# A change to a kernel

A Trainium2 kernel in raw Bass. Each change is traced through the code before it is run; then its result is given, and at the end why.

## The inputs

The reference program's inputs, by name, type and shape:

~~~text
L0_attn_x: float32 [16, 512, 128]
L0_attn_Wq: float32 [128, 128]
L0_attn_bq: float32 [128]
L0_attn_Wk: float32 [128, 128]
L0_attn_bk: float32 [128]
L0_attn_Wv: float32 [128, 128]
L0_attn_bv: float32 [128]
L0_attn_Wo: float32 [128, 128]
L0_attn_bo: float32 [128]
L0_attn_relative_k: float32 [255, 8]
L0_attn_relative_v: float32 [255, 8]
L0_ffn_router_w: float32 [128, 8]
L0_ffn_router_b: float32 [8]
L0_ffn_w1: float32 [8, 128, 256]
L0_ffn_b1: float32 [8, 256]
L0_ffn_w2: float32 [8, 256, 128]
L0_ffn_b2: float32 [8, 128]
L0_ffn_sw1: float32 [2, 128, 256]
L0_ffn_sb1: float32 [2, 256]
L0_ffn_sw2: float32 [2, 256, 128]
L0_ffn_sb2: float32 [2, 128]
~~~

## The kernel

This version passes the check below. Parts that the changes do not touch are left out, as marked.

~~~python
import math
from contextlib import ExitStack
import numpy as np
import concourse.bass as bass
from concourse import mybir
F32 = mybir.dt.float32
F16 = mybir.dt.float16
U32 = mybir.dt.uint32
U8 = mybir.dt.uint8
ALU = mybir.AluOpType
ACT = mybir.ActivationFunctionType
AX_X = mybir.AxisListType.X
P = 128
B, L, D = 16, 512, 128
H, DK = 16, 8
MAX_LEN = 128
NE, NS, HID = 8, 2, 256
EXPERTS = NS + NE
LN_EPS = 1e-5
SCALE = float(np.float32(1.0) / np.sqrt(DK).astype(np.float32))
PAIRS = B // 2
TOK = 2 * L
QT = 4
QUADS = 8
ROWS = QT * QUADS
STEPS = L // ROWS
RT = L // P
TILES = STEPS * QUADS
REL_K = 3 * QT * DK
WIN = L + ROWS - QT
RK_COLS = 2 * L - QT
RV_COLS = (L - ROWS) + L
NT = B * L // P
TPB = L // P
S_BANKS = 4
START = 1
LAG = 2
ACT_EVAC = (0, 1, 2, 4, 5, 6)
DVE_EVAC = (3, 7)
M4, M16, IOTA, M8 = 0, 4, 20, 28
IDENT = 36
CONSTS = IDENT + P
def attention_ffn(nc, x, wq_t, wk_t, wv_t, wo_t, bq, bk, bv, bo, rk_win, rv_win, rw, rb, w1, w2, b2,
                  sw1, sw2, sb2, b1_cols, consts, rel_scratch, out):
    with ExitStack() as ctx:
        def sb(name, shape, dt=F32):
            return ctx.enter_context(nc.sbuf_tensor(name, shape, dt))
        def sem(name):
            return ctx.enter_context(nc.semaphore(name))
        ps = ctx.enter_context(nc.psum_tensor("ps", [P, 8, 512], F32))
# ... lines 51 to 59 left out
        wq_s, wk_s, wv_s, wo_s = (sb(n, [P, D]) for n in ("wq_s", "wk_s", "wv_s", "wo_s"))
        bq_col, bk_col, bks_col = (sb(n, [P, 1]) for n in ("bq_col", "bk_col", "bks_col"))
        bq_row, bv_row, bo_row = (sb(n, [P, D]) for n in ("bq_row", "bv_row", "bo_row"))
        rk3 = sb("rk3", [REL_K, RK_COLS])
        rk_split = sb("rk_split", [REL_K, RK_COLS], F16)
        rw_s = sb("rw_s", [P, NE])
        rb_row = sb("rb_row", [P, NE])
        w1_s = sb("w1_s", [P, EXPERTS, HID])
        w2_s = sb("w2_s", [P, EXPERTS, 2, D])
        b1_s = sb("b1_s", [P, EXPERTS, 2])
        b2_s = sb("b2_s", [EXPERTS, D])
        half_pow = sb("half_pow", [P, 8])
        e_const = sb("e_const", [P, TPB])
        settled = sb("settled", [P, 1])
        stats = sb("stats", [P, 8, 6])
        mv = sb("mv", [P, 8, 2])
# ... lines 76 to 94 left out
        probs_t = sb("probs_t", [P, QUADS, RT, P])
# ... lines 96 to 101 left out
        h_t = q_nat[:].rearrange("p b l c -> p b (l c)")
# ... lines 103 to 107 left out
        e_gap = sb("e_gap", [P, TPB])
        prob2 = sb("prob2", [P, TPB, 2])
        pick = sb("pick", [P, TPB, 2, NE])
        comb = sb("comb", [P, 2, TPB, EXPERTS])
        comb_t = sb("comb_t", [EXPERTS, L])
        acc = sb("acc", [P, 2, TPB, D])
        hid = probs[:, 0:4, :].rearrange("p (e k) c -> p e k c", e=2)
        loaded = sem("loaded")
        setup_dve = sem("setup_dve")
        setup_pool = sem("setup_pool")
        x_landed, q_twice_landed, k_both_landed = sem("x_landed"), sem("q_twice_landed"), sem("k_both_landed")
        x_batch_landed = sem("x_batch_landed")
        var_ready, rstd_ready, xn_ready, xn_tr = sem("var_ready"), sem("rstd_ready"), sem("xn_ready"), sem("xn_tr")
        xn_t_ready, proj_done, hi_ready = sem("xn_t_ready"), sem("proj_done"), sem("hi_ready")
        dve_link, ln_link = sem("dve_link"), sem("ln_link")
# ... lines 123 to 128 left out
        av_v_done, av_r_done, v_red, r_red = sem("av_v_done"), sem("av_r_done"), sem("v_red"), sem("r_red")
        step_link = sem("step_link")
        rel_tr, rel_t_ready, rel_stored = sem("rel_tr"), sem("rel_t_ready"), sem("rel_stored")
        rel_landed, rel_nat_tr, o_ready, wo_done = sem("rel_landed"), sem("rel_nat_tr"), sem("o_ready"), sem("wo_done")
        ffn_link, x1_var, x1_rstd = sem("ffn_link"), sem("x1_var"), sem("x1_rstd")
        hn_ready, hn_tr, h_ready = sem("hn_ready"), sem("hn_tr"), sem("h_ready")
        gate_done, gap_ready, e_gap_ready, comb_ready = sem("gate_done"), sem("gap_ready"), sem("e_gap_ready"), sem("comb_ready")
        comb_tr, comb_t_ready, bias_done, acc_ready = sem("comb_tr"), sem("comb_t_ready"), sem("bias_done"), sem("acc_ready")
        up_done, gelu_done, down_done, y_used = sem("up_done"), sem("gelu_done"), sem("down_done"), sem("y_used")
        final_ready, stored = sem("final_ready"), sem("stored")
        LOADS = 24
        SETUP_DVE = 8
        SETUP_POOL = 3
        counted = (ln_link, x_landed, q_twice_landed, k_both_landed, x_batch_landed, av_r_done, av_v_done, bias_done, comb_ready, comb_t_ready, comb_tr, down_done, dve_link,
                   e_gap_ready, evac_act, evac_dve, exp_done, ffn_link, final_ready, gap_ready, gate_done,
                   gelu_done, h_ready, hi_ready, hn_ready, hn_tr, inv_done, max_done, norm_done,
                   o_ready, operands_ready, proj_done, q_rel_ready, q_rel_tr, q_split_ready, r_red, rel_landed,
                   rel_nat_tr, rel_stored, rel_t_ready, rel_tr, rk_landed, rstd_ready, rv_landed, score_done,
                   stat_ready, stat_rel_ready, step_link, stored, tr_done, up_done, v_red, var_ready,
                   wo_done, x1_rstd, x1_var, xn_ready, xn_t_ready, xn_tr, y_used)
        block = ctx.enter_context(nc.Block())
        def bank_h(bank, n):
            return ps[:, bank, :].bitcast(F16)[:, 0:n]
        @block.sync
        def _(sp):
            for semaphore in counted:
                sp.sem_inc(semaphore, START)
            def load(dst, src):
                sp.dma_start(dst, src).then_inc(loaded, 16)
            x_rows = x.rearrange("(n t p) d -> n p t d", t=8, p=P)
            sp.dma_start(x_pair[:], x_rows[0, :, :, :]).then_inc(x_landed, 16)
            load(const[:], consts)
            for dst, src in ((wq_s, wq_t), (wk_s, wk_t), (wv_s, wv_t), (wo_s, wo_t)):
                load(dst[:], src)
            for dst, src in ((bq_col, bq), (bk_col, bk)):
                load(dst[:], src.rearrange("(p a) -> p a", a=1))
            for dst, src in ((bq_row, bq), (bv_row, bv), (bo_row, bo), (rb_row, rb)):
                load(dst[:], src.partition_broadcast(P))
            for piece in range(3):
                load(rk3[piece * 32:piece * 32 + 32, :], rk_win)
            load(rw_s[:], rw)
            load(w1_s[:, 0:NS, :], sw1.rearrange("e d h -> d e h"))
            load(w1_s[:, NS:, :], w1.rearrange("e d h -> d e h"))
            for k in range(2):
                load(w2_s[:, 0:NS, k, :], sw2[:, k * P:(k + 1) * P, :].rearrange("e h d -> h e d"))
                load(w2_s[:, NS:, k, :], w2[:, k * P:(k + 1) * P, :].rearrange("e h d -> h e d"))
            load(b1_s[:], b1_cols)
            load(b2_s[0:NS, :], sb2)
            load(b2_s[NS:, :], b2)
            def value_window(s, multiplied):
                at = sp.snap(sp.to_reg(ROWS * DK * 4 * s))
                blocks = rv_win.bitcast(U8)[:, bass.ds(at, RT * P * DK * 4)].rearrange("p (t c) -> p t c", t=RT)
                sp.wait_ge(av_r_done, START + multiplied)
                sp.dma_start(rv_step[:].bitcast(U8), blocks[:, :, 0:ROWS * DK * 4]).then_inc(rv_landed, 16)
            def double(pair):
                sp.wait_ge(hi_ready, START + pair * 4 + 2)
                for half in range(2):
                    for copy in range(2):
                        sp.dma_start(q_twice[64 * copy:64 * copy + 64, half, :], q_hi[64 * half:64 * half + 64, :]).then_inc(q_twice_landed, 16)
                sp.wait_ge(hi_ready, START + pair * 4 + 4)
                sp.wait_ge(operands_ready, START + pair * 6 + 4)
                for half in range(2):
                    for piece, keys in enumerate((k_hi, k_lo)):
                        sp.dma_start(k_both[64 * piece:64 * piece + 64, half, :], keys[64 * half:64 * half + 64, :]).then_inc(k_both_landed, 16)
            def pair_windows(pair, ahead):
                with sp.Fori(0, STEPS) as s:
# ... lines 195 to 233 left out
            store(B - 1, 1)
            sp.wait_ge(stored, START + 16 * B)
        @block.gpsimd
        def _(pool):
            nc.gpsimd.memset(half_pow[:], -0.5).then_inc(setup_pool, 1)
            nc.gpsimd.memset(e_const[:], math.e).then_inc(setup_pool, 1)
            nc.gpsimd.memset(comb[:], 1.0 / NS).then_inc(setup_pool, 1)
            pool.wait_ge(setup_pool, SETUP_POOL)
            pool.wait_ge(setup_dve, SETUP_DVE)
            def relative_queries(s):
                quads = q_rel[:, bass.ds(s * QUADS, QUADS), :, :].rearrange("k q g h -> k (q g) h")
                nc.gpsimd.tensor_tensor(
                    stat_rel[:].rearrange("k q g l h -> k (q g) l h"),
                    quads.unsqueeze(2).broadcast_to([REL_K, QUADS * 4, QT, DK]),
                    mask4h[0:REL_K].unsqueeze(1).broadcast_to([REL_K, QUADS * 4, QT, DK]), ALU.mult).then_inc(stat_rel_ready, 1)
            def normalise(done, q):
                pool.wait_ge(inv_done, START + done + q + 1)
                nc.gpsimd.tensor_tensor(probs[:, q, :], probs[:, q, :], inv_sum[:, q:q + 1].broadcast_to([P, L]),
                                        ALU.mult).then_inc(norm_done, 1)
            def deviations(pair):
                pool.wait_ge(var_ready, START + pair + 1)
                nc.gpsimd.tensor_tensor(rstd[:], var_eps[:], half_pow[:], ALU.pow).then_inc(rstd_ready, 1)
            def pair_steps(pair, ahead):
                pool.wait_ge(q_rel_ready, START + (pair + 1) * 4)
                relative_queries(0)
                with pool.Fori(0, STEPS - 1) as s:
                    for q in range(QUADS):
                        if q == 6:
                            pool.wait_ge(score_done, START + pair * TILES + (s + 1) * QUADS)
                            relative_queries(s + 1)
                        normalise(pair * TILES + s * QUADS, q)
                for q in range(QUADS):
                    normalise(pair * TILES + (STEPS - 1) * QUADS, q)
                if ahead:
                    deviations(pair + 1)
            deviations(0)
            with pool.Fori(0, PAIRS - 1) as pair:
                pair_steps(pair, True)
            pair_steps(PAIRS - 1, False)
            def prepare(b):
                pool.wait_ge(x1_var, START + b + 1)
                nc.gpsimd.tensor_tensor(rstd[:, 0:TPB], var_eps[:, 0:TPB], half_pow[:, 0:TPB], ALU.pow).then_inc(x1_rstd, 1)
                pool.wait_ge(gap_ready, START + b + 1)
                nc.gpsimd.tensor_tensor(e_gap[:], e_const[:], gap[:], ALU.pow).then_inc(e_gap_ready, 1)
            with pool.Fori(0, B) as b:
                prepare(b)
        @block.scalar
        def _(act):
            act.wait_ge(loaded, 16 * LOADS)
            act.wait_ge(setup_dve, SETUP_DVE)
            def rows_t(pair):
                for half in range(2):
                    act.wait_ge(xn_tr, START + pair * 2 + half + 1)
                    nc.scalar.activation(xn_t[:, half * L:(half + 1) * L], ps[:, half, :], ACT.Copy).then_inc(xn_t_ready, 1)
            def high_halves(pair, n, hi, bias, bank):
                for b in range(2):
                    act.wait_ge(proj_done, START + pair * 8 + n + b + 1)
                    nc.scalar.activation(hi[:, b * L:(b + 1) * L], ps[:, bank + b, :], ACT.Identity,
                                         bias=bias[:, 0:1]).then_inc(hi_ready, 1)
            def relative_queries(pair, b):
                for half in range(2):
                    n = b * 2 + half
                    act.wait_ge(q_rel_tr, START + pair * 4 + n + 1)
                    nc.scalar.activation(q_rel[:, :, n, :], bank_h(n, 8 * P)[0:REL_K, :].rearrange("k (h q) -> k q h", h=DK),
                                         ACT.Copy).then_inc(q_rel_ready, 1)
            def key_window(pair, s):
                act.wait_ge(score_done, START + pair * TILES + s * QUADS)
                act.dma_start(rk_step[:], rk_split[:, bass.ds(L - ROWS - ROWS * s, WIN)]).then_inc(rk_landed, 16)
            def evacuate(pair, s, q):
                act.wait_ge(tr_done, START + pair * TILES + s * QUADS + q + 1)
                nc.scalar.activation(probs_t[:, q, :, :].rearrange("p r c -> p (r c)"), ps[:, 4 + q % 2, :], ACT.Copy).then_inc(evac_act, 1)
            def exponentials(pair, s, q, first):
                act.wait_ge(max_done, START + pair * TILES + s * QUADS + q + 1)
# ... lines 307 to 310 left out
            def rel_out(pair, s):
                act.wait_ge(rel_tr, START + pair * STEPS + s + 1)
                nc.scalar.activation(rel_t[:, bass.ds(s, 1), :, :].rearrange("p s a c -> p (s a c)"), ps[0:32, 6, 256:512],
                                     ACT.Copy).then_inc(rel_t_ready, 1)
            def step(pair, s, first=False, rel=True):
                for q in range(QUADS):
                    if not first and q in ACT_EVAC:
                        evacuate(pair, s - 1, q)
                    if rel and q == 5:
                        rel_out(pair, s - 2)
                    if q:
                        exponentials(pair, s, q - 1, first)
                exponentials(pair, s, QUADS - 1, first)
            def last_step(pair, ahead):
# ... lines 325 to 333 left out
                            high_halves(pair + 1, 0, q_hi, bq_col, 2)
                        if q == 5:
                            high_halves(pair + 1, 2, k_hi, bks_col, 0)
                if ahead:
                    for b in range(2):
                        relative_queries(pair + 1, b)
                rel_out(pair, STEPS - 1)
            def pair_steps(pair, ahead):
                step(pair, 0, first=True, rel=False)
                key_window(pair, 1)
                act.wait_ge(rel_stored, START + pair * 16)
                step(pair, 1, rel=False)
                key_window(pair, 2)
                with act.Fori(2, STEPS - 1) as s:
                    step(pair, s)
                    key_window(pair, s + 1)
                step(pair, STEPS - 1)
                if ahead:
                    key_window(pair + 1, 0)
                last_step(pair, ahead)
# ... lines 354 to 358 left out
                relative_queries(0, b)
            with act.Fori(0, PAIRS - 1) as pair:
                pair_steps(pair, True)
            pair_steps(PAIRS - 1, False)
            def prepare_h(b, slot):
                act.wait_ge(hn_tr, START + b + 1)
                nc.scalar.activation(h_t[:, slot, :], ps[:, 0, :], ACT.Copy).then_inc(h_ready, 1)
            def batch(b, slot, ahead):
                for e in range(EXPERTS):
                    for k in range(2):
                        act.wait_ge(up_done, START + b * 20 + e * 2 + k + 1)
                        act.wait_ge(down_done, START + b * EXPERTS + max(e - 1, 0))
                        nc.scalar.activation(hid[:, e % 2, k, :], ps[:, 4 + k, :], ACT.Gelu, bias=b1_s[:, e, k:k + 1]).then_inc(gelu_done, 1)
                    if ahead and e == 4:
                        prepare_h(b + 1, 1 - slot)
                    if ahead and e == 9:
                        prepare_weights(b + 1)
            def prepare_weights(b):
                act.wait_ge(comb_tr, START + b + 1)
                nc.scalar.activation(comb_t[:], ps[0:EXPERTS, 1, :], ACT.Copy).then_inc(comb_t_ready, 1)
            prepare_h(0, 0)
            prepare_weights(0)
# ... lines 381 to 386 left out
        def _(dve):
            dve.wait_ge(loaded, 16 * LOADS)
            nc.vector.tensor_copy(mask16h[:], const[:, M16:M16 + H]).then_inc(setup_dve, 1)
            nc.vector.tensor_copy(mask8h[:], const[:, M8:M8 + DK]).then_inc(setup_dve, 1)
            nc.vector.tensor_copy(mask4h[:], m4.unsqueeze(2).broadcast_to([P, QT, DK])).then_inc(setup_dve, 1)
            nc.vector.tensor_copy(identh[:], ident).then_inc(setup_dve, 1)
            nc.vector.tensor_copy(rk_split[:], rk3[:]).then_inc(setup_dve, 1)
            nc.vector.tensor_scalar(wk_s[:], wk_s[:], SCALE, None, ALU.mult).then_inc(setup_dve, 1)
            nc.vector.tensor_scalar(bks_col[:], bk_col[:], SCALE, None, ALU.mult).then_inc(setup_dve, 1)
            dve.wait_ge(setup_dve, 7)
            nc.vector.tensor_tensor(rk_split[32:64, :], rk3[32:64, :], rk_split[32:64, :], ALU.subtract).then_inc(setup_dve, 1)
# ... lines 398 to 400 left out
                def __init__(self, semaphore, before):
                    self.semaphore, self.before, self.n = semaphore, before, 0
                def __call__(self, ins):
                    self.n += 1
                    ins.then_inc(self.semaphore, 1)
                def wait(self):
                    dve.wait_ge(self.semaphore, START + self.before + self.n)
                def settle(self):
                    self.wait()
                    nc.vector.memset(settled[:], 0.0)
            LN_LINKS, SPLIT_LINKS = 9, 4
# ... lines 412 to 448 left out
            def values(pair):
                for b in range(2):
                    dve.wait_ge(proj_done, START + pair * 8 + 7 + b)
                    nc.vector.tensor_tensor(v_s[:, b * 4:b * 4 + 4, :], ps[:, b, :].rearrange("p (t c) -> p t c", t=RT),
                                            bv_row[:].unsqueeze(1).broadcast_to([P, RT, D]), ALU.add).then_inc(operands_ready, 1)
# ... lines 454 to 467 left out
            def evacuate(pair, s, q):
                dve.wait_ge(tr_done, START + pair * TILES + s * QUADS + q + 1)
                nc.vector.tensor_copy(probs_t[:, q, :, :].rearrange("p r c -> p (r c)"), ps[:, 4 + q % 2, :]).then_inc(evac_dve, 1)
            def reciprocal(pair, s, q, first):
                dve.wait_ge(exp_done, START + pair * TILES + s * QUADS + q + 1)
                if not first:
                    dve.wait_ge(norm_done, START + pair * TILES + (s - 1) * QUADS + q + 1)
                nc.vector.reciprocal(inv_sum[:, q:q + 1], row_sum[:, q:q + 1]).then_inc(inv_done, 1)
            STEP_LINKS = 2
            def reduce_products(pair, s):
                link = Links(step_link, (pair * STEPS + s) * STEP_LINKS)
                dve.wait_ge(av_v_done, START + pair * STEPS + s + 1)
                link(nc.vector.tensor_tensor(v_masked[:], ps[:, 6, 0:256].rearrange("p (c h) -> p c h", h=4),
                                             m4.unsqueeze(1).broadcast_to([P, 2 * ROWS, 4]), ALU.mult))
                link.wait()
                for b in range(2):
                    last = nc.vector.tensor_reduce(attn_t[:, bass.ds(pair * TOK + b * L + s * ROWS, ROWS)],
                                                   v_masked[:, b * ROWS:(b + 1) * ROWS, :], op=ALU.add, axis=AX_X)
                last.then_inc(v_red, 1)
                dve.wait_ge(av_r_done, START + pair * STEPS + s + 1)
                link(nc.vector.tensor_tensor(r_masked[:], ps[:, 7, 0:256].rearrange("p (g l h) -> p g l h", l=QT, h=DK),
                                             m4.unsqueeze(1).unsqueeze(3).broadcast_to([P, 8, QT, DK]), ALU.mult))
                link.wait()
                nc.vector.tensor_reduce(rel_o[:].rearrange("p a (g h) -> p (a g) h", h=DK), r_masked[:].rearrange("p g l h -> p g h l"),
                                        op=ALU.add, axis=AX_X).then_inc(r_red, 1)
            def step(pair, s, first=False, more=True):
                for q in range(QUADS):
                    if not first and q in DVE_EVAC:
                        evacuate(pair, s - 1, q)
                    dve.wait_ge(score_done, START + pair * TILES + s * QUADS + q + 1)
                    nc.vector.tensor_reduce(neg_max[:, q:q + 1], ps[:, q % S_BANKS, :], op=ALU.max, axis=AX_X,
                                            negate=True).then_inc(max_done, 1)
                    if q >= LAG:
                        reciprocal(pair, s, q - LAG, first)
                for q in range(QUADS - LAG, QUADS):
                    reciprocal(pair, s, q, first)
                if more:
                    queries(pair, s + 1)
            def first_queries(pair):
                dve.wait_ge(q_twice_landed, START + (pair + 1) * 64)
                queries(pair, 0)
            def last_step(pair, ahead):
# ... lines 510 to 516 left out
                if ahead:
                    split_queries(pair + 1)
                    first_queries(pair + 1)
                reduce_products(pair, STEPS - 1)
                if ahead:
                    values(pair + 1)
            def pair_steps(pair, ahead):
                step(pair, 0, first=True)
                with dve.Fori(1, STEPS - 1) as s:
                    step(pair, s)
                    reduce_products(pair, s - 1)
                step(pair, STEPS - 1, more=False)
                if ahead:
                    variances(pair + 1)
                reduce_products(pair, STEPS - 2)
                last_step(pair, ahead)
# ... lines 533 to 542 left out
            FFN_LINKS = 13
            def prepare_attention(b, link):
                dve.wait_ge(rel_nat_tr, START + b + 1)
                nc.vector.tensor_tensor(o_sum_t, ps[:, 0, :], attn_t[:, bass.ds(b * L, L)], ALU.add).then_inc(o_ready, 1)
            def prepare_residual(b, slot, link):
                dve.wait_ge(wo_done, START + b + 1)
                rows = acc[:, slot, :, :]
                dve.wait_ge(x_batch_landed, START + (b + 1) * 16)
                link(nc.vector.tensor_tensor(xn[:, 0:TPB, :], ps[:, 1, :].rearrange("p (t d) -> p t d", t=TPB), x_batch, ALU.add))
                link.wait()
                link(nc.vector.tensor_tensor(rows, xn[:, 0:TPB, :], bo_row[:].unsqueeze(1).broadcast_to([P, TPB, D]), ALU.add))
                link.wait()
                for t in range(TPB):
                    last = nc.vector.bn_stats(stats[:, t, :], acc[:, slot, t, :])
                link(last)
                link.settle()
                for t in range(TPB):
                    last = nc.vector.bn_aggr(mv[:, t, :], stats[:, t, :])
                link(last)
                link.wait()
                nc.vector.tensor_scalar(var_eps[:, 0:TPB], mv[:, 0:TPB, 1], LN_EPS, None, ALU.add).then_inc(x1_var, 1)
            def prepare_norm(b, slot, link):
                dve.wait_ge(x1_rstd, START + b + 1)
                for t in range(TPB):
                    last = nc.vector.tensor_scalar(xn[:, t, :], acc[:, slot, t, :], mv[:, t, 0:1], rstd[:, t:t + 1],
                                                   ALU.subtract, ALU.mult)
                last.then_inc(hn_ready, 1)
            def prepare_gates(b, link):
                dve.wait_ge(gate_done, START + b + 1)
                link(nc.vector.tensor_tensor(gates[:], ps[:, 2, 0:TPB * NE].rearrange("p (t e) -> p t e", t=TPB),
                                             rb_row[:].unsqueeze(1).broadcast_to([P, TPB, NE]), ALU.add))
                link.settle()
                for t in range(TPB):
                    last = nc.vector.max(top8[:, t, :], gates[:, t, :])
                link(last)
                link.settle()
                for t in range(TPB):
                    last = nc.vector.max_index(top_i[:, t, :], top8[:, t, :], gates[:, t, :])
                link(last)
                link.wait()
                link(nc.vector.tensor_copy(top_f[:], top_i[:, :, 0:2]))
                nc.vector.tensor_tensor(gap[:], top8[:, :, 1], top8[:, :, 0], ALU.subtract).then_inc(gap_ready, 1)
            def prepare_comb(b, slot, link):
                dve.wait_ge(e_gap_ready, START + b + 1)
                link(nc.vector.tensor_scalar(prob2[:, :, 1], e_gap[:], 1.0, None, ALU.add))
                link.wait()
                link(nc.vector.reciprocal(prob2[:, :, 0], prob2[:, :, 1]))
                link.wait()
                link(nc.vector.tensor_tensor(prob2[:, :, 1], prob2[:, :, 0], e_gap[:], ALU.mult))
                link.wait()
                for t in range(TPB):
                    for j in range(2):
                        last = nc.vector.tensor_scalar(pick[:, t, j, :], iota8, top_f[:, t, j:j + 1], prob2[:, t, j:j + 1],
                                                       ALU.is_equal, ALU.mult)
                link(last)
                link.wait()
                nc.vector.tensor_tensor(comb[:, slot, :, NS:], pick[:, :, 0, :], pick[:, :, 1, :], ALU.add).then_inc(comb_ready, 1)
            def prepare_bias(b, slot, link):
                dve.wait_ge(bias_done, START + b + 1)
                link(nc.vector.tensor_tensor(acc[:, slot, :, :], ps[:, 3, :].rearrange("p (t d) -> p t d", t=TPB),
                                             acc[:, slot, :, :], ALU.add))
                link.wait()
            def expert(b, slot, e):
                dve.wait_ge(down_done, START + b * EXPERTS + e + 1)
                for t in range(TPB):
                    last = nc.vector.scalar_tensor_tensor(acc[:, slot, t, :], ps[:, 6 + e % 2, t * D:(t + 1) * D],
                                                          comb[:, slot, t, e:e + 1], acc[:, slot, t, :], ALU.mult, ALU.add)
                last.then_inc(final_ready if e == EXPERTS - 1 else y_used, 1)
                if e < EXPERTS - 1:
                    dve.wait_ge(y_used, START + b * (EXPERTS - 1) + e + 1)
                else:
                    dve.wait_ge(final_ready, START + b + 1)
            def batch(b, slot, ahead):
                link = Links(ffn_link, (b + 1) * FFN_LINKS)
                for e in range(EXPERTS):
                    expert(b, slot, e)
                    if ahead:
                        if e == 0:
                            prepare_attention(b + 1, link)
                        if e == 1:
                            dve.wait_ge(stored, START + (b + 1 - 1) * 16)
                            prepare_residual(b + 1, 1 - slot, link)
                        if e == 2:
                            prepare_norm(b + 1, 1 - slot, link)
                        if e == 5:
                            prepare_gates(b + 1, link)
                        if e == 6:
                            prepare_comb(b + 1, 1 - slot, link)
                        if e == 9:
                            prepare_bias(b + 1, 1 - slot, link)
                assert not ahead or link.n == FFN_LINKS, link.n
            link = Links(ffn_link, 0)
            prepare_attention(0, link)
            prepare_residual(0, 0, link)
            prepare_norm(0, 0, link)
            prepare_gates(0, link)
            prepare_comb(0, 0, link)
            prepare_bias(0, 0, link)
            assert link.n == FFN_LINKS, link.n
            with dve.Fori(0, B // 2 - 1) as i:
                batch(2 * i, 0, True)
                batch(2 * i + 1, 1, True)
# ... lines 645 to 647 left out
        def _(pe):
            pe.wait_ge(loaded, 16 * LOADS)
            pe.wait_ge(setup_dve, SETUP_DVE)
            def rows_t(pair):
# ... lines 652 to 656 left out
            def project(w, bank):
                for b in range(2):
                    nc.tensor.matmul(ps[:, bank + b, :], w[:], xn_t[:, b * L:(b + 1) * L], start=True, stop=True).then_inc(proj_done, 1)
            def project_queries(pair):
                pe.wait_ge(xn_t_ready, START + pair * 2 + 2)
                project(wq_s, 2)
            def project_keys(pair):
                project(wk_s, 0)
# ... lines 665 to 671 left out
            def relative_queries(pair, b):
                if b == 0:
                    pe.wait_ge(operands_ready, START + pair * 6 + 4)
                pe.wait_ge(q_split_ready, START + pair * 4 + b * 2 + 2)
                for half in range(2):
                    for h in range(8):
                        pieces = q_split[:, b, half * 8 + h, :, :, :].rearrange("p a l d -> p (a l d)")
                        last = nc.tensor.transpose(bank_h(b * 2 + half, 8 * P)[0:REL_K, h * P:(h + 1) * P], pieces, identh[:])
                    last.then_inc(q_rel_tr, 1)
# ... lines 681 to 750 left out
            def step(pair, s, first=False, rel=True):
                for q in range(QUADS):
                    if not first:
                        transposes(pair, s - 1, q)
                    if rel and q == 4:
                        rel_transposes(pair, s - 2)
                    scores(pair, s, q, first)
                if not first:
                    value_products(pair, s - 1)
                    relative_products(pair, s - 1)
# ... lines 761 to 787 left out
            def pair_steps(pair, ahead):
                step(pair, 0, first=True, rel=False)
                step(pair, 1, rel=False)
                with pe.Fori(2, STEPS) as s:
                    step(pair, s)
                last_step(pair, ahead)
# ... lines 794 to 799 left out
            project_values(0)
            operands(0)
            with pe.Fori(0, PAIRS - 1) as pair:
                pair_steps(pair, True)
            pair_steps(PAIRS - 1, False)
            pe.wait_ge(rel_t_ready, START + PAIRS * STEPS)
            def prepare_attention(b):
                pe.wait_ge(rel_landed, START + (b + 1) * 16 * TPB)
                for t in range(TPB):
                    last = nc.tensor.transpose(ps[:, 0, t * P:(t + 1) * P], rel_nat[:, t, :, :].rearrange("p h d -> p (h d)"), ident)
                last.then_inc(rel_nat_tr, 1)
            def prepare_output(b):
                pe.wait_ge(o_ready, START + b + 1)
                for t in range(TPB):
                    last = nc.tensor.matmul(ps[:, 1, t * D:(t + 1) * D], o_sum_t[:, t * P:(t + 1) * P], wo_s[:], start=True, stop=True)
                last.then_inc(wo_done, 1)
            def prepare_h(b):
                pe.wait_ge(hn_ready, START + b + 1)
                for t in range(TPB):
                    last = nc.tensor.transpose(ps[:, 0, t * P:(t + 1) * P], xn[:, t, :], ident)
                last.then_inc(hn_tr, 1)
            def prepare_gates(b, slot):
                pe.wait_ge(h_ready, START + b + 1)
                for t in range(TPB):
                    last = nc.tensor.matmul(ps[:, 2, t * NE:(t + 1) * NE], h_t[:, slot, t * P:(t + 1) * P], rw_s[:], start=True, stop=True)
                last.then_inc(gate_done, 1)
            def prepare_comb(b, slot):
                pe.wait_ge(comb_ready, START + b + 1)
                for t in range(TPB):
                    last = nc.tensor.transpose(ps[0:EXPERTS, 1, t * P:(t + 1) * P], comb[:, slot, t, :], ident)
                last.then_inc(comb_tr, 1)
            def prepare_bias(b):
                pe.wait_ge(comb_t_ready, START + b + 1)
                for t in range(TPB):
                    last = nc.tensor.matmul(ps[:, 3, t * D:(t + 1) * D], comb_t[:, t * P:(t + 1) * P], b2_s[:], start=True, stop=True)
                last.then_inc(bias_done, 1)
            def up(b, slot, e):
                for k in range(2):
                    pe.wait_ge(gelu_done, START + b * 20 + (e * 2 + k - 1 if e else 0))
                    nc.tensor.matmul(ps[:, 4 + k, :], w1_s[:, e, k * P:(k + 1) * P], h_t[:, slot, :], start=True, stop=True).then_inc(up_done, 1)
            def down(b, e):
                pe.wait_ge(gelu_done, START + b * 20 + e * 2 + 2)
                if e >= 2:
                    pe.wait_ge(y_used, START + b * (EXPERTS - 1) + e - 1)
                else:
                    pe.wait_ge(final_ready, START + b)
                for t in range(TPB):
                    for k in range(2):
                        last = nc.tensor.matmul(ps[:, 6 + e % 2, t * D:(t + 1) * D], hid[:, e % 2, k, t * P:(t + 1) * P], w2_s[:, e, k, :],
                                                start=k == 0, stop=k == 1)
                last.then_inc(down_done, 1)
            def batch(b, slot, ahead):
                up(b, slot, 0)
                for e in range(EXPERTS):
                    if e + 1 < EXPERTS:
                        up(b, slot, e + 1)
                    down(b, e)
                    if ahead:
                        if e == 0:
                            prepare_attention(b + 1)
                        if e == 1:
                            prepare_output(b + 1)
                        if e == 3:
                            prepare_h(b + 1)
                        if e == 4:
                            prepare_gates(b + 1, 1 - slot)
                        if e == 7:
                            prepare_comb(b + 1, 1 - slot)
                        if e == 9:
                            prepare_bias(b + 1)
            prepare_attention(0)
            prepare_output(0)
            prepare_h(0)
            prepare_gates(0, 0)
            prepare_comb(0, 0)
            prepare_bias(0)
            with pe.Fori(0, B // 2 - 1) as i:
                batch(2 * i, 0, True)
                batch(2 * i + 1, 1, True)
            batch(B - 2, 0, True)
            batch(B - 1, 1, False)
def relative_windows(table_k, table_v):
    n = 2 * MAX_LEN - 1
    def at(apart):
        index = apart + MAX_LEN - 1
        return np.clip(np.where(index < 0, index + n, index), 0, n - 1)
    rows, cols = np.arange(QT)[:, None], np.arange(RK_COLS)[None, :]
    keys = table_k[at(cols - (L - QT) - rows)]
    rk = np.ascontiguousarray(keys.transpose(0, 2, 1).reshape(QT * DK, RK_COLS))
    part, cols = np.arange(P)[:, None], np.arange(RV_COLS)[None, :]
# ... lines 890 to 900 left out
def kernel(**inputs):
# ... lines 902 to 919 left out
    for name, a in arrays.items():
        a = np.ascontiguousarray(a)
        in_map["in_" + name] = a
        args.append(nc.dram_tensor("in_" + name, a.shape, mybir.dt.from_np(a.dtype), kind="ExternalInput").ap())
    args.append(nc.dram_tensor("rel_scratch", (B * H, L * DK), F32, kind="Internal").ap())
    args.append(nc.dram_tensor("out", (B * L, D), F32, kind="ExternalOutput").ap())
# ... lines 926 to 929 left out
~~~

## The check

Each version is built for the chip and then run in the instruction-level simulator with its race detector on. The run must end, and the outputs must be finite and agree with the reference within bounds. A version can fail by a data race, a semaphore race, a deadlock, NaN or inf, wrong values, a read of memory that it has not written, or a refusal by the build. The simulator fills memory that was never written with NaN and refuses most reads of bytes that still belong to an earlier tile.

## Change 1, to the kernel above

~~~diff
--- before.py
+++ after.py
@@ -34,6 +34,9 @@
 TPB = L // P
 S_BANKS = 4
 START = 1
+W_SCALE = 64.0
+LOOK = 2
+SLOTS = 4
 LAG = 2
 ACT_EVAC = (0, 1, 2, 4, 5, 6)
 DVE_EVAC = (3, 7)
@@ -66,6 +69,8 @@
         rb_row = sb("rb_row", [P, NE])
         w1_s = sb("w1_s", [P, EXPERTS, HID])
         w2_s = sb("w2_s", [P, EXPERTS, 2, D])
+        w1_h, w1_l = (sb(n, [P, EXPERTS, HID], F16) for n in ("w1_h", "w1_l"))
+        w2_h, w2_l = (sb(n, [P, EXPERTS, 2, D], F16) for n in ("w2_h", "w2_l"))
         b1_s = sb("b1_s", [P, EXPERTS, 2])
         b2_s = sb("b2_s", [EXPERTS, D])
         half_pow = sb("half_pow", [P, 8])
@@ -111,8 +116,12 @@
         comb = sb("comb", [P, 2, TPB, EXPERTS])
         comb_t = sb("comb_t", [EXPERTS, L])
         acc = sb("acc", [P, 2, TPB, D])
+        h_hi, h_lo = (sb(n, [P, 2, L], F16) for n in ("h_hi", "h_lo"))
+        halves = probs_t[:].rearrange("p q r c -> p (q r c)").bitcast(F16).rearrange("p (a s k c) -> p a s k c", a=2, s=SLOTS, k=2)
+        hid_h, hid_l = halves[:, 0], halves[:, 1]
         hid = probs[:, 0:4, :].rearrange("p (e k) c -> p e k c", e=2)
-        loaded = sem("loaded")
+        loaded, ffn_loaded = sem("loaded"), sem("ffn_loaded")
+        w_high, w_low = sem("w_high"), sem("w_low")
         setup_dve = sem("setup_dve")
         setup_pool = sem("setup_pool")
         x_landed, q_twice_landed, k_both_landed = sem("x_landed"), sem("q_twice_landed"), sem("k_both_landed")
@@ -132,20 +141,23 @@
         rel_landed, rel_nat_tr, o_ready, wo_done = sem("rel_landed"), sem("rel_nat_tr"), sem("o_ready"), sem("wo_done")
         ffn_link, x1_var, x1_rstd = sem("ffn_link"), sem("x1_var"), sem("x1_rstd")
         hn_ready, hn_tr, h_ready = sem("hn_ready"), sem("hn_tr"), sem("h_ready")
+        h_low, hid_high, hid_low = sem("h_low"), sem("hid_high"), sem("hid_low")
         gate_done, gap_ready, e_gap_ready, comb_ready = sem("gate_done"), sem("gap_ready"), sem("e_gap_ready"), sem("comb_ready")
         comb_tr, comb_t_ready, bias_done, acc_ready = sem("comb_tr"), sem("comb_t_ready"), sem("bias_done"), sem("acc_ready")
         up_done, gelu_done, down_done, y_used = sem("up_done"), sem("gelu_done"), sem("down_done"), sem("y_used")
         final_ready, stored = sem("final_ready"), sem("stored")
-        LOADS = 24
+        LOADS = 13
+        FFN_LOADS = 11
         SETUP_DVE = 8
         SETUP_POOL = 3
-        counted = (ln_link, x_landed, q_twice_landed, k_both_landed, x_batch_landed, av_r_done, av_v_done, bias_done, comb_ready, comb_t_ready, comb_tr, down_done, dve_link,
+        counted = (h_low, hid_high, ln_link, x_landed, q_twice_landed, k_both_landed, x_batch_landed, av_r_done, av_v_done, bias_done, comb_ready, comb_t_ready, comb_tr, dve_link,
                    e_gap_ready, evac_act, evac_dve, exp_done, ffn_link, final_ready, gap_ready, gate_done,
                    gelu_done, h_ready, hi_ready, hn_ready, hn_tr, inv_done, max_done, norm_done,
                    o_ready, operands_ready, proj_done, q_rel_ready, q_rel_tr, q_split_ready, r_red, rel_landed,
                    rel_nat_tr, rel_stored, rel_t_ready, rel_tr, rk_landed, rstd_ready, rv_landed, score_done,
                    stat_ready, stat_rel_ready, step_link, stored, tr_done, up_done, v_red, var_ready,
                    wo_done, x1_rstd, x1_var, xn_ready, xn_t_ready, xn_tr, y_used)
+        counted_back = (down_done, hid_low)
         block = ctx.enter_context(nc.Block())
         def bank_h(bank, n):
             return ps[:, bank, :].bitcast(F16)[:, 0:n]
@@ -153,28 +165,33 @@
         def _(sp):
             for semaphore in counted:
                 sp.sem_inc(semaphore, START)
+            for semaphore in counted_back:
+                sp.sem_inc(semaphore, SLOTS)
             def load(dst, src):
                 sp.dma_start(dst, src).then_inc(loaded, 16)
+            def load_ffn(dst, src):
+                sp.dma_start(dst, src).then_inc(ffn_loaded, 16)
             x_rows = x.rearrange("(n t p) d -> n p t d", t=8, p=P)
             sp.dma_start(x_pair[:], x_rows[0, :, :, :]).then_inc(x_landed, 16)
             load(const[:], consts)
-            for dst, src in ((wq_s, wq_t), (wk_s, wk_t), (wv_s, wv_t), (wo_s, wo_t)):
+            for piece in range(3):
+                load(rk3[piece * 32:piece * 32 + 32, :], rk_win)
+            for dst, src in ((wq_s, wq_t), (wk_s, wk_t), (wv_s, wv_t)):
                 load(dst[:], src)
             for dst, src in ((bq_col, bq), (bk_col, bk)):
                 load(dst[:], src.rearrange("(p a) -> p a", a=1))
             for dst, src in ((bq_row, bq), (bv_row, bv), (bo_row, bo), (rb_row, rb)):
                 load(dst[:], src.partition_broadcast(P))
-            for piece in range(3):
-                load(rk3[piece * 32:piece * 32 + 32, :], rk_win)
-            load(rw_s[:], rw)
-            load(w1_s[:, 0:NS, :], sw1.rearrange("e d h -> d e h"))
-            load(w1_s[:, NS:, :], w1.rearrange("e d h -> d e h"))
+            load_ffn(wo_s[:], wo_t)
+            load_ffn(rw_s[:], rw)
+            load_ffn(w1_s[:, 0:NS, :], sw1.rearrange("e d h -> d e h"))
+            load_ffn(w1_s[:, NS:, :], w1.rearrange("e d h -> d e h"))
             for k in range(2):
-                load(w2_s[:, 0:NS, k, :], sw2[:, k * P:(k + 1) * P, :].rearrange("e h d -> h e d"))
-                load(w2_s[:, NS:, k, :], w2[:, k * P:(k + 1) * P, :].rearrange("e h d -> h e d"))
-            load(b1_s[:], b1_cols)
-            load(b2_s[0:NS, :], sb2)
-            load(b2_s[NS:, :], b2)
+                load_ffn(w2_s[:, 0:NS, k, :], sw2[:, k * P:(k + 1) * P, :].rearrange("e h d -> h e d"))
+                load_ffn(w2_s[:, NS:, k, :], w2[:, k * P:(k + 1) * P, :].rearrange("e h d -> h e d"))
+            load_ffn(b1_s[:], b1_cols)
+            load_ffn(b2_s[0:NS, :], sb2)
+            load_ffn(b2_s[NS:, :], b2)
             def value_window(s, multiplied):
                 at = sp.snap(sp.to_reg(ROWS * DK * 4 * s))
                 blocks = rv_win.bitcast(U8)[:, bass.ds(at, RT * P * DK * 4)].rearrange("p (t c) -> p t c", t=RT)
@@ -237,7 +254,7 @@
         def _(pool):
             nc.gpsimd.memset(half_pow[:], -0.5).then_inc(setup_pool, 1)
             nc.gpsimd.memset(e_const[:], math.e).then_inc(setup_pool, 1)
-            nc.gpsimd.memset(comb[:], 1.0 / NS).then_inc(setup_pool, 1)
+            nc.gpsimd.memset(comb[:], 1.0 / NS / W_SCALE).then_inc(setup_pool, 1)
             pool.wait_ge(setup_pool, SETUP_POOL)
             pool.wait_ge(setup_dve, SETUP_DVE)
             def relative_queries(s):
@@ -270,13 +287,31 @@
             with pool.Fori(0, PAIRS - 1) as pair:
                 pair_steps(pair, True)
             pair_steps(PAIRS - 1, False)
-            def prepare(b):
+            def deviations_after(b):
                 pool.wait_ge(x1_var, START + b + 1)
                 nc.gpsimd.tensor_tensor(rstd[:, 0:TPB], var_eps[:, 0:TPB], half_pow[:, 0:TPB], ALU.pow).then_inc(x1_rstd, 1)
+            def gate_exponentials(b):
                 pool.wait_ge(gap_ready, START + b + 1)
                 nc.gpsimd.tensor_tensor(e_gap[:], e_const[:], gap[:], ALU.pow).then_inc(e_gap_ready, 1)
-            with pool.Fori(0, B) as b:
-                prepare(b)
+            def low_rows(b, slot, e):
+                pool.wait_ge(hid_high, START + b * EXPERTS + e + 1)
+                n = slot * EXPERTS + e
+                nc.gpsimd.tensor_tensor(hid_l[:, n % SLOTS, :, :], hid[:, n % 2, :, :], hid_h[:, n % SLOTS, :, :],
+                                        ALU.subtract).then_inc(hid_low, 1)
+            def batch(b, slot, ahead):
+                for e in range(EXPERTS):
+                    low_rows(b, slot, e)
+                    if ahead and e == 2:
+                        deviations_after(b + 1)
+                    if ahead and e == 6:
+                        gate_exponentials(b + 1)
+            deviations_after(0)
+            gate_exponentials(0)
+            with pool.Fori(0, B // 2 - 1) as i:
+                batch(2 * i, 0, True)
+                batch(2 * i + 1, 1, True)
+            batch(B - 2, 0, True)
+            batch(B - 1, 1, False)
         @block.scalar
         def _(act):
             act.wait_ge(loaded, 16 * LOADS)
@@ -337,6 +372,10 @@
                 if ahead:
                     for b in range(2):
                         relative_queries(pair + 1, b)
+                else:
+                    act.wait_ge(ffn_loaded, 16 * FFN_LOADS)
+                    nc.scalar.activation(w1_h[:], w1_s[:], ACT.Copy, scale=W_SCALE).then_inc(w_high, 1)
+                    nc.scalar.activation(w2_h[:], w2_s[:], ACT.Copy, scale=W_SCALE).then_inc(w_high, 1)
                 rel_out(pair, STEPS - 1)
             def pair_steps(pair, ahead):
                 step(pair, 0, first=True, rel=False)
@@ -362,13 +401,21 @@
             pair_steps(PAIRS - 1, False)
             def prepare_h(b, slot):
                 act.wait_ge(hn_tr, START + b + 1)
+                nc.scalar.activation(h_hi[:, slot, :], ps[:, 0, :], ACT.Copy).then_inc(h_ready, 1)
                 nc.scalar.activation(h_t[:, slot, :], ps[:, 0, :], ACT.Copy).then_inc(h_ready, 1)
+            def hidden(b, slot, e):
+                n = slot * EXPERTS + e
+                act.wait_ge(hid_low, SLOTS + b * EXPERTS + e - 1)
+                for k in range(2):
+                    act.wait_ge(up_done, START + b * 20 + e * 2 + k + 1)
+                    nc.scalar.activation(hid[:, n % 2, k, :], ps[:, 4 + k, :], ACT.Gelu, bias=b1_s[:, e, k:k + 1],
+                                         scale=1.0 / W_SCALE).then_inc(gelu_done, 1)
+                act.wait_ge(down_done, SLOTS + b * EXPERTS + e - SLOTS + 1)
+                act.wait_ge(gelu_done, START + b * 20 + e * 2 + 2)
+                nc.scalar.activation(hid_h[:, n % SLOTS, :, :], hid[:, n % 2, :, :], ACT.Copy).then_inc(hid_high, 1)
             def batch(b, slot, ahead):
                 for e in range(EXPERTS):
-                    for k in range(2):
-                        act.wait_ge(up_done, START + b * 20 + e * 2 + k + 1)
-                        act.wait_ge(down_done, START + b * EXPERTS + max(e - 1, 0))
-                        nc.scalar.activation(hid[:, e % 2, k, :], ps[:, 4 + k, :], ACT.Gelu, bias=b1_s[:, e, k:k + 1]).then_inc(gelu_done, 1)
+                    hidden(b, slot, e)
                     if ahead and e == 4:
                         prepare_h(b + 1, 1 - slot)
                     if ahead and e == 9:
@@ -520,6 +567,12 @@
                 reduce_products(pair, STEPS - 1)
                 if ahead:
                     values(pair + 1)
+                else:
+                    dve.wait_ge(ffn_loaded, 16 * FFN_LOADS)
+                    nc.vector.tensor_scalar(b2_s[:], b2_s[:], W_SCALE, None, ALU.mult).then_inc(w_low, 1)
+                    for n, (weights, high, low) in enumerate(((w1_s, w1_h, w1_l), (w2_s, w2_h, w2_l))):
+                        dve.wait_ge(w_high, n + 1)
+                        nc.vector.scalar_tensor_tensor(low[:], weights[:], W_SCALE, high[:], ALU.mult, ALU.subtract).then_inc(w_low, 1)
             def pair_steps(pair, ahead):
                 step(pair, 0, first=True)
                 with dve.Fori(1, STEPS - 1) as s:
@@ -567,6 +620,9 @@
                     last = nc.vector.tensor_scalar(xn[:, t, :], acc[:, slot, t, :], mv[:, t, 0:1], rstd[:, t:t + 1],
                                                    ALU.subtract, ALU.mult)
                 last.then_inc(hn_ready, 1)
+            def prepare_low(b, slot):
+                dve.wait_ge(h_ready, START + 2 * b + 1)
+                nc.vector.tensor_tensor(h_lo[:, slot, :], ps[:, 0, :], h_hi[:, slot, :], ALU.subtract).then_inc(h_low, 1)
             def prepare_gates(b, link):
                 dve.wait_ge(gate_done, START + b + 1)
                 link(nc.vector.tensor_tensor(gates[:], ps[:, 2, 0:TPB * NE].rearrange("p (t e) -> p t e", t=TPB),
@@ -584,7 +640,7 @@
                 nc.vector.tensor_tensor(gap[:], top8[:, :, 1], top8[:, :, 0], ALU.subtract).then_inc(gap_ready, 1)
             def prepare_comb(b, slot, link):
                 dve.wait_ge(e_gap_ready, START + b + 1)
-                link(nc.vector.tensor_scalar(prob2[:, :, 1], e_gap[:], 1.0, None, ALU.add))
+                link(nc.vector.tensor_scalar(prob2[:, :, 1], e_gap[:], 1.0, W_SCALE, ALU.add, ALU.mult))
                 link.wait()
                 link(nc.vector.reciprocal(prob2[:, :, 0], prob2[:, :, 1]))
                 link.wait()
@@ -603,7 +659,7 @@
                                              acc[:, slot, :, :], ALU.add))
                 link.wait()
             def expert(b, slot, e):
-                dve.wait_ge(down_done, START + b * EXPERTS + e + 1)
+                dve.wait_ge(down_done, SLOTS + b * EXPERTS + e + 1)
                 for t in range(TPB):
                     last = nc.vector.scalar_tensor_tensor(acc[:, slot, t, :], ps[:, 6 + e % 2, t * D:(t + 1) * D],
                                                           comb[:, slot, t, e:e + 1], acc[:, slot, t, :], ALU.mult, ALU.add)
@@ -624,6 +680,8 @@
                             prepare_residual(b + 1, 1 - slot, link)
                         if e == 2:
                             prepare_norm(b + 1, 1 - slot, link)
+                        if e == 4:
+                            prepare_low(b + 1, 1 - slot)
                         if e == 5:
                             prepare_gates(b + 1, link)
                         if e == 6:
@@ -635,6 +693,7 @@
             prepare_attention(0, link)
             prepare_residual(0, 0, link)
             prepare_norm(0, 0, link)
+            prepare_low(0, 0)
             prepare_gates(0, link)
             prepare_comb(0, 0, link)
             prepare_bias(0, 0, link)
@@ -803,6 +862,7 @@
                 pair_steps(pair, True)
             pair_steps(PAIRS - 1, False)
             pe.wait_ge(rel_t_ready, START + PAIRS * STEPS)
+            pe.wait_ge(ffn_loaded, 16 * FFN_LOADS)
             def prepare_attention(b):
                 pe.wait_ge(rel_landed, START + (b + 1) * 16 * TPB)
                 for t in range(TPB):
@@ -819,7 +879,7 @@
                     last = nc.tensor.transpose(ps[:, 0, t * P:(t + 1) * P], xn[:, t, :], ident)
                 last.then_inc(hn_tr, 1)
             def prepare_gates(b, slot):
-                pe.wait_ge(h_ready, START + b + 1)
+                pe.wait_ge(h_ready, START + 2 * b + 2)
                 for t in range(TPB):
                     last = nc.tensor.matmul(ps[:, 2, t * NE:(t + 1) * NE], h_t[:, slot, t * P:(t + 1) * P], rw_s[:], start=True, stop=True)
                 last.then_inc(gate_done, 1)
@@ -834,26 +894,36 @@
                     last = nc.tensor.matmul(ps[:, 3, t * D:(t + 1) * D], comb_t[:, t * P:(t + 1) * P], b2_s[:], start=True, stop=True)
                 last.then_inc(bias_done, 1)
             def up(b, slot, e):
+                if e == 0:
+                    pe.wait_ge(h_low, START + b + 1)
                 for k in range(2):
                     pe.wait_ge(gelu_done, START + b * 20 + (e * 2 + k - 1 if e else 0))
-                    nc.tensor.matmul(ps[:, 4 + k, :], w1_s[:, e, k * P:(k + 1) * P], h_t[:, slot, :], start=True, stop=True).then_inc(up_done, 1)
-            def down(b, e):
-                pe.wait_ge(gelu_done, START + b * 20 + e * 2 + 2)
+                    cols = slice(k * P, (k + 1) * P)
+                    nc.tensor.matmul(ps[:, 4 + k, :], w1_h[:, e, cols], h_hi[:, slot, :], start=True, stop=False)
+                    nc.tensor.matmul(ps[:, 4 + k, :], w1_h[:, e, cols], h_lo[:, slot, :], start=False, stop=False)
+                    nc.tensor.matmul(ps[:, 4 + k, :], w1_l[:, e, cols], h_hi[:, slot, :], start=False, stop=True).then_inc(up_done, 1)
+            def down(b, slot, e):
+                pe.wait_ge(hid_low, SLOTS + b * EXPERTS + e + 1)
                 if e >= 2:
                     pe.wait_ge(y_used, START + b * (EXPERTS - 1) + e - 1)
                 else:
                     pe.wait_ge(final_ready, START + b)
+                place = (slot * EXPERTS + e) % SLOTS
                 for t in range(TPB):
                     for k in range(2):
-                        last = nc.tensor.matmul(ps[:, 6 + e % 2, t * D:(t + 1) * D], hid[:, e % 2, k, t * P:(t + 1) * P], w2_s[:, e, k, :],
-                                                start=k == 0, stop=k == 1)
+                        rows = slice(t * P, (t + 1) * P)
+                        y = ps[:, 6 + e % 2, t * D:(t + 1) * D]
+                        nc.tensor.matmul(y, hid_h[:, place, k, rows], w2_h[:, e, k, :], start=k == 0, stop=False)
+                        nc.tensor.matmul(y, hid_h[:, place, k, rows], w2_l[:, e, k, :], start=False, stop=False)
+                        last = nc.tensor.matmul(y, hid_l[:, place, k, rows], w2_h[:, e, k, :], start=False, stop=k == 1)
                 last.then_inc(down_done, 1)
             def batch(b, slot, ahead):
-                up(b, slot, 0)
                 for e in range(EXPERTS):
-                    if e + 1 < EXPERTS:
-                        up(b, slot, e + 1)
-                    down(b, e)
+                    if e + LOOK < EXPERTS:
+                        up(b, slot, e + LOOK)
+                    elif ahead:
+                        up(b + 1, 1 - slot, e + LOOK - EXPERTS)
+                    down(b, slot, e)
                     if ahead:
                         if e == 0:
                             prepare_attention(b + 1)
@@ -870,6 +940,9 @@
             prepare_attention(0)
             prepare_output(0)
             prepare_h(0)
+            pe.wait_ge(w_low, 3)
+            for e in range(LOOK):
+                up(0, 0, e)
             prepare_gates(0, 0)
             prepare_comb(0, 0)
             prepare_bias(0)
~~~

### Trace

1. The diff, hunk by hunk.
- Constants: W_SCALE 64, LOOK 2, SLOTS 4.
- SBUF: F16 w1_h, w1_l, w2_h, w2_l, h_hi, h_lo. hid_h and hid_l are F16 views of probs_t.
- Semaphores: ffn_loaded, w_high, w_low, h_low, hid_high and hid_low are new. LOADS becomes 13 and FFN_LOADS 11. down_done and hid_low start at 4.
- Sync: loads split over two semaphores and reordered.
- Pool: comb fill scaled; low_rows added; deviations_after and gate_exponentials placed at e == 2 and e == 6.
- Scalar: weight halves made after the last pair; prepare_h makes two copies of bank 0; hidden replaces the Gelu loop.
- Vector: low weight halves, b2_s scaled, prepare_low, prob2 scaled, down_done base 4.
- Tensor: waits for ffn_loaded and w_low; up and down take three matmuls per product; up runs two experts ahead; two ups are placed before prepare_gates(0, 0) in the prologue.

2. Load counts. `load`: consts 1, rk3 3, weights 3, columns 2, rows 4, total 13. `load_ffn`: wo 1, rw 1, w1 2, w2 4, b1 1, b2 2, total 11. Both constants agree. wo_s, rw_s, b1_s and b2_s are first used in the printed FFN code after a wait for ffn_loaded on PE, ACT and DVE.

3. View size. probs_t holds 8*4*128 = 4096 fp32 per partition, which is 8192 F16. The view asks for 2*4*2*512 = 8192, so it fits exactly. The new weights take 20480 bytes and h_hi plus h_lo 4096. The total is not formable because the declarations are partly left out.

4. Do the slot indices stay continuous over batches? n = slot*10 + e runs over 0..19 for two batches, and 20 is a multiple of 4 and of 2, so with g = 10b + e the slot is g % 4 and hid's half is g % 2.
- ACT overwrites hid_h after `down_done >= 4 + g - 4 + 1 = g + 1`. down g-4 brings the value to 4 + (g-4) + 1 = g + 1. For g = 0..3 the initial 4 meets it.
- ACT overwrites hid after `hid_low >= 4 + g - 1 = g + 3`, the value after Pool's row g-2. At g = 0 the need is 3 against 4; at g = 159 it is 162, reached by row 157.
- Pool writes hid_l after hid_high for g, which ACT raises only behind its down_done wait. The ring is protected.

5. Weight halves. The ACT copies raise w_high to 1 and 2, and DVE waits n + 1 before each subtraction. b2_s and the two low halves raise w_low to 3, which PE awaits before the first up. All are in SBUF, and the scale is undone by 1/64 in the Gelu and in comb and prob2. Bias: b2_s times 64, with comb divided by 64, gives the old sum. The values agree on paper.

6. prepare_low. DVE waits `h_ready >= START + 2 * b + 1`, which the first ACT copy meets, while the second ACT copy also reads bank 0. For b = 0 nothing printed orders DVE's read of bank 0 against that second ACT read. The Trainium skill's PSUM page counts two engines reading one bank and quadrant as a collision. Whether the simulator reports read against read is not settled by the code, so this stands as a possible fault. In steady state the DVE read follows down(b, 4), which PE issues behind up(b, 6) and its wait for the Gelu of expert 5, queued after both copies.

7. Steady lookahead. At e = 8 of batch b, PE runs up(b + 1, ., 0), waiting for gelu_done START + 20(b + 1), which includes expert 9's Gelus. up(b, ., 9) went out at e = 7. ACT's hidden for expert 9 needs hid_low of expert 7 and down of expert 5, both available. h_low for b + 1 comes from DVE at e == 4. PE therefore advances here. At e = 3, prepare_h waits for hn_ready, which DVE gives after x1_rstd. Pool gives that after x1_var, which depends only on PE's e = 0 and e = 1 work. No cycle appears in the loop.

8. Can the prologue advance in the same way? PE's order is now:
`prepare_h(0)`, `pe.wait_ge(w_low, 3)`, `up(0, 0, 0)`, `up(0, 0, 1)`, `prepare_gates(0, 0)`, `prepare_comb(0, 0)`.
up(0, 0, 0) waits for h_low START + 1 = 2, given by DVE's prepare_low(0, 0), and for gelu_done >= START + 0 = 1, met by the initial increment. Both k matmul groups run, and up_done reaches 3.
up(0, 0, 1), k = 0, waits `gelu_done, START + b * 20 + (e * 2 + k - 1 if e else 0)` = 1 + 0 + 1 = 2. It needs one real Gelu.

9. Who raises gelu_done from 1 to 2? In the printed code only `hidden` does, called from ACT's batch. ACT's prologue, untouched by the diff, is `prepare_h(0, 0)` then `prepare_weights(0)`, and then the batches.
prepare_weights(0) begins with `act.wait_ge(comb_tr, START + b + 1)` = 2. comb_tr starts at 1, and its only printed increment is at the end of PE's prepare_comb, the first call being `prepare_comb(0, 0)`. That call stands behind up(0, 0, 1) on PE.

10. The cycle: PE at up(0, 0, 1) waits for ACT's first Gelu, and ACT at prepare_weights(0) waits for PE's prepare_comb(0, 0). Could the lines left out after ACT's prepare_weights(0) break it? They come later on the same queue, behind the blocked wait. Engine queues are taken in order on ACT, and PE's reorder window pulls only LDWEIGHTS ahead, so neither wait is passed. The old prologue had no up before prepare_comb and prepare_bias, so ACT could finish prepare_weights(0) first. With LOOK = 1 the loop would only have run up(0, 0, 0), which the initial value meets; LOOK = 2 brings in the failing wait.

11. Other engines at that point. DVE passes prepare_low(0, 0) and stops in prepare_gates at gate_done >= 2. Pool passes deviations_after(0) and stops at gap_ready. Neither can raise gelu_done or comb_tr. All four compute engines stand still, and sync waits for results.

12. Weighing. The cycle between gelu_done and comb_tr is fixed by program order and values, so it holds on every schedule. The read-against-read of bank 0 in step 6 comes slightly earlier but depends on timing and on whether the detector counts it. The forecast is a hang at the start of the FFN phase, with PE at gelu_done >= 2 and ACT at comb_tr >= 2.

Verdict before the run: it deadlocks (chance of passing: 3 in 100).

### Result

The version failed with a data race.

~~~text
PsumBankConflict: PSUM bank conflict (core 0): DVE READ(ps) and the earlier Activation READ(ps) both use PSUM bank 0, partitions 0-31, and nothing orders them: the earlier instruction is Activation instruction #2132 and engine DVE is only synchronized with Activation instructions through #2131.
Prior Instruction I-1347 : ACT Activation out=[dt.float32@q_nat_set:[[1024, 128], [1, 512]]] in=[dt.float32@ps_set:[[4096, 128], [1, 512]], 0, 1, 0] func=ActivationFunctionType.Copy  update:S[h_ready]++1
Current Instruction I-2677 : DVE TensorTensor wait:S[h_ready]>=2 out=[dt.float16@h_lo_set:[[1024, 128], [1, 512]]] in=[dt.float32@ps_set:[[4096, 128], [1, 512]], dt.float16@h_hi_set:[[1024, 128], [1, 512]]] op=AluOpType.subtract  update:S[h_low]++1
~~~

## Trying a fix

Step 6 found it: DVE I-2677 waits `h_ready` >= 2, which leaves ACT's second copy, I-1347 (#2132), unordered on bank 0. The wait must count both copies. Steps 8 to 10 give a deadlock behind it, so the prologue ups must follow `prepare_bias(0)`.

~~~diff
--- before.py
+++ after.py
@@ -622,5 +622,5 @@
                 last.then_inc(hn_ready, 1)
             def prepare_low(b, slot):
-                dve.wait_ge(h_ready, START + 2 * b + 1)
+                dve.wait_ge(h_ready, START + 2 * b + 2)
                 nc.vector.tensor_tensor(h_lo[:, slot, :], ps[:, 0, :], h_hi[:, slot, :], ALU.subtract).then_inc(h_low, 1)
             def prepare_gates(b, link):
@@ -942,9 +942,9 @@
             prepare_h(0)
             pe.wait_ge(w_low, 3)
-            for e in range(LOOK):
-                up(0, 0, e)
             prepare_gates(0, 0)
             prepare_comb(0, 0)
             prepare_bias(0)
+            for e in range(LOOK):
+                up(0, 0, e)
             with pe.Fori(0, B // 2 - 1) as i:
                 batch(2 * i, 0, True)
~~~

The count 2 * b + 2 puts DVE's read behind both ACT reads in every batch. With the ups last, `comb_tr` and `comb_t_ready` release ACT into its first Gelu before `up(0, 0, 1)` needs it. `w_low` still guards `b2_s`. The steady loop's counts close without a cycle. The remaining risk is a left-out alias of `probs_t`, or a numerical bound, that the early stop hid. A pass is likely. Chance of passing: 80 in 100.

The patched version passed the check.

The run confirms the two hunks together, though not on a chip; neither was tested alone, so the hang was never seen. The patch cures the race. "must follow `prepare_bias(0)`" is false: `up(0, 0, 1)` needs only to follow `prepare_comb(0, 0)`, and by the printed waits `up(0, 0, 0)` could stay earlier; that order was not run. "`comb_tr` and `comb_t_ready` release ACT" is half false: ACT raises `comb_t_ready`, which releases PE.

## Why change 1 failed

The deciding rule is in the message and in the Trainium skill's PSUM page: two engines on one bank and quadrant must be ordered, reads included. In the base kernel ACT made one copy and `prepare_low` did not exist.

For the hang, a wait whose count is not yet reached can pass only if what raises its semaphore does not itself stand behind that wait.

A chip can be harmed: that page measured ScalarE-read with VectorE-read overlaps raising PSUM_COLLISION and mostly returning wrong data. Whether these two reads overlap in time on a chip is not run.

The trace in hindsight. Step 6 found the exact pair, then left it open: "Whether the simulator reports read against read is not settled by the code". The page cited there names reads against reads as collisions, and the missing order at b = 0 needed no timing to establish. Step 12 then ranked the pair as one that "depends on timing" below the hang. The printed code decides the order: `up(0, 0, 0)` first waits for `h_low` to reach 2, which only `prepare_low` raises it to, so the conflicting read always comes before PE reaches the blocking wait.

The hang of steps 8 to 10 recounts correctly. It was not run, because the race stopped the simulation first. The patched version does not have it, since `prepare_comb(0, 0)` now precedes the two `up` calls. The steady-state argument of step 6 also holds. Step 7 says that `x1_var` "depends only on PE's e = 0 and e = 1 work", which leaves out the waits of DVE for `x_batch_landed` and `stored` before it; what raises those two is in left-out lines.

To carry over. When a change adds an engine's access to a PSUM bank, reads included, check that it is ordered against every access of another engine to the same bank and quadrant, not just against the copy whose result it needs. When two faults are found, see whether the blocked wait can be reached only through the racing instruction.
